# Layer-0 scatter one-hots: built on the Vector engine instead of copied by the Scalar engine, with the column numbers read from PSUM for most of the layer

A Trainium2 kernel in raw Bass, reviewed for correctness before it was run.

## The reference

~~~python
import numpy as np
import jax
import jax.numpy as jnp
def _softmax(x, axis=-1):
    return jax.nn.softmax(x, axis=axis)
def _gelu(x):
    return jax.nn.gelu(x, approximate=True)
def _silu(x):
    return jax.nn.silu(x)
def _sigmoid(x):
    return jax.nn.sigmoid(x)
def _layernorm(x, axis=-1, eps=1e-05):
    m = jnp.mean(x, axis=axis, keepdims=True)
    v = jnp.var(x, axis=axis, keepdims=True)
    return (x - m) / jnp.sqrt(v + eps)
def _scatter_add(tgt, idx, src, axis=0):
    return tgt.at[idx].add(src)
def _segment_sum(src, seg, n):
    return jax.ops.segment_sum(src, seg, n)
kernel_name = 'mk_gnn_resnorm_d2_gnn_r8_4248de'
def setup_inputs(seed: int=0):
    np.random.seed(seed)
    _w = jnp.asarray
    def _rec_inputs():
        import jax
        import jax.numpy as jnp
        _gk = jax.random.key(seed)
        x = -0.0001006 + 1 * jax.random.normal(jax.random.fold_in(_gk, 1), (12500, 48), jnp.float32)
        src = jax.random.randint(jax.random.fold_in(_gk, 2), (200000,), 0, 12500, jnp.int32)
        dst = jax.random.randint(jax.random.fold_in(_gk, 3), (200000,), 0, 12500, jnp.int32)
        _o = jnp.argsort(dst, stable=True)
        src = src[_o]
        dst = dst[_o]
        edge_attr_32 = 0.000189758 + 1.00013 * jax.random.normal(jax.random.fold_in(_gk, 12), (200000, 32), jnp.float32)
        edge_attr_48 = -4.21973e-05 + 0.999841 * jax.random.normal(jax.random.fold_in(_gk, 13), (200000, 48), jnp.float32)
        return (x, src, dst, edge_attr_32, edge_attr_48)
    x, src, dst, edge_attr_32, edge_attr_48 = _rec_inputs()
    def _L0_gnn_setup():
        import jax, jax.numpy as jnp
        import numpy as np
        N_NODES = 12500
        key = jax.random.key(seed)
        k1, k2, k3, k4, k5, k6 = jax.random.split(key, 6)
        node_dim, edge_dim, hidden = (48, 32, 128)
        E = 200000
        x = jax.random.normal(k1, (N_NODES, node_dim), dtype=jnp.float32)
        edge_index = jax.random.randint(k2, (2, E), 0, N_NODES, dtype=jnp.int64)
        edge_attr = jax.random.normal(k3, (E, edge_dim), dtype=jnp.float32)
        in_dim = 2 * node_dim + edge_dim
        s1 = 1.0 / np.sqrt(in_dim)
        s2 = 1.0 / np.sqrt(hidden)
        W1 = jax.random.uniform(k4, (in_dim, hidden), minval=-s1, maxval=s1, dtype=jnp.float32)
        b1 = jax.random.uniform(k5, (hidden,), minval=-s1, maxval=s1, dtype=jnp.float32)
        W2 = jax.random.uniform(k6, (hidden, node_dim), minval=-s2, maxval=s2, dtype=jnp.float32)
        b2 = jnp.zeros((node_dim,), dtype=jnp.float32)
        return {'x': x, 'edge_index': edge_index, 'edge_attr': edge_attr, 'W1': W1, 'b1': b1, 'W2': W2, 'b2': b2}
    _L0_gnn_all = _L0_gnn_setup()
    _L0_gnn_in = {k: v for k, v in _L0_gnn_all.items() if k in ('W1', 'b1', 'W2', 'b2')}
    del _L0_gnn_all
    def _L1_gnn_setup():
        import jax, jax.numpy as jnp
        import numpy as np
        N_NODES = 12500
        N_EDGES = 200000
        D_FEAT = 48
        key = jax.random.key(seed)
        k1, k2, k3, k4 = jax.random.split(key, 4)
        node_feat = jax.random.normal(k1, (N_NODES, D_FEAT), dtype=jnp.float32)
        edge_feat = jax.random.normal(k2, (N_EDGES, D_FEAT), dtype=jnp.float32)
        src = jax.random.randint(k3, (N_EDGES,), 0, N_NODES, dtype=jnp.int32)
        dst = jax.random.randint(k4, (N_EDGES,), 0, N_NODES, dtype=jnp.int32)
        eps = jnp.zeros((1,), dtype=jnp.float32)
        return {'node_feat': node_feat, 'edge_feat': edge_feat, 'src': src, 'dst': dst, 'eps': eps}
    _L1_gnn_all = _L1_gnn_setup()
    _L1_gnn_in = {k: v for k, v in _L1_gnn_all.items() if k in ('eps',)}
    del _L1_gnn_all
    return {'x': x, 'src': src, 'dst': dst, 'edge_attr_32': edge_attr_32, 'edge_attr_48': edge_attr_48, 'L0_gnn_W1': _L0_gnn_in['W1'], 'L0_gnn_b1': _L0_gnn_in['b1'], 'L0_gnn_W2': _L0_gnn_in['W2'], 'L0_gnn_b2': _L0_gnn_in['b2'], 'L1_gnn_eps': _L1_gnn_in['eps']}
def reference(x, src, dst, edge_attr_32, edge_attr_48, L0_gnn_W1, L0_gnn_b1, L0_gnn_W2, L0_gnn_b2, L1_gnn_eps):
    import jax
    import jax.numpy as jnp
    def _L0_gnn_ref(x, edge_index, edge_attr, W1, b1, W2, b2):
        import jax, jax.numpy as jnp
        import numpy as np
        N_NODES = 12500
        src, dst = (edge_index[0], edge_index[1])
        x_i = x[dst]
        x_j = x[src]
        tmp = jnp.concatenate([x_i, x_j, edge_attr], axis=1)
        h = jax.nn.relu(tmp @ W1 + b1)
        msg = h @ W2 + b2
        out = jax.ops.segment_sum(msg, dst, num_segments=N_NODES)
        return out
    def _L1_gnn_ref(node_feat, edge_feat, src, dst, eps):
        import jax, jax.numpy as jnp
        import numpy as np
        N_NODES = 12500
        N_EDGES = 200000
        D_FEAT = 48
        m = jax.nn.relu(node_feat[src] + edge_feat)
        neigh = jax.ops.segment_sum(m, dst, num_segments=N_NODES)
        return (1.0 + eps[0]) * node_feat + neigh
    edge_index = jnp.stack([src, dst])
    x = _layernorm(x + _L0_gnn_ref(x, edge_index, edge_attr_32, L0_gnn_W1, L0_gnn_b1, L0_gnn_W2, L0_gnn_b2), axis=-1)
    x = _layernorm(x + _L1_gnn_ref(x, edge_attr_48, src, dst, L1_gnn_eps), axis=-1)
    return x
_drawn_inputs = setup_inputs
def setup_inputs(seed=0):
    import zlib
    import numpy as np
    out = dict(_drawn_inputs(seed))
    spreads = {'L0_gnn_b2': (0.0, 0.1)}
    factors = {}
    for name, (base, spread) in spreads.items():
        noise = np.random.default_rng([zlib.crc32(name.encode()), seed]).standard_normal(out[name].shape)
        drawn = base * np.exp(spread * noise) if base else spread * noise
        out[name] = jnp.asarray(drawn.astype(out[name].dtype))
    for name, factor in factors.items():
        out[name] = (out[name] * factor).astype(out[name].dtype)
    return out
~~~

## The kernel before

This version passed the check below.

Parts that the change does not touch are left out, as marked.

~~~python
import math
from contextlib import ExitStack
import concourse.bass as bass
from concourse import mybir
F32 = mybir.dt.float32
F32R = mybir.dt.float32r
I32 = mybir.dt.int32
U32 = mybir.dt.uint32
ALU = mybir.AluOpType
ACT = mybir.ActivationFunctionType
AX = mybir.AxisListType
N = 12500
D = 48
DE = 32
H = 128
E = 200000
P = 128
TILES = 4
GE = P * TILES
UNROLL = 4
WIN = 48
GROUPS = -(-E // GE)
ITERS = -(-GROUPS // UNROLL)
LAST = GROUPS - 1 - (ITERS - 1) * UNROLL
SLOTS = ITERS * UNROLL
EPAD = SLOTS * GE
HALVES = SLOTS // 2
CHUNKS = 10
CN = N // CHUNKS
CB = 10
NP = CN // CB
PAIRS = SLOTS // 2
PARTS = 2
RING = 8
TALL = P // 2
SUMS = 2 * D + 1
MSGW = 100
HB = CB // 2
PIECES = 2 * CHUNKS
EARLY = CHUNKS - 1
NORM_ITER = ITERS - 1 - 2 * EARLY
ACCW = P * ITERS
XROWS = N + 1
TROWS = -(-(XROWS + P) // P) * P
NORM_EPS = 1e-5
PLACED = 3
BANKS = 4
SPLIT_X = 8
FIRST_PICK, LAST_PICK = SPLIT_X + PIECES // 4 + 1, 2 * ITERS - 3
SPLIT_X1 = LAST_PICK
LAST_HALVES = ((EARLY - 1, 1), (EARLY, 1))
ROUND = 1.5 * 2 ** 23
FIRST = 4
LISTED, SPLITS = 3, 4
SRC_AT = PIECES * HB * D - SLOTS * TILES
def plan(rates, last_group):
    picks, units, done, begun = [], {}, 0, None
    for s, rate in rates:
        units[s] = []
        for n in range(math.ceil(done), math.ceil(done + rate)):
            at, end = s + (n - done) / rate, s + (n + 1 - done) / rate
            if n % CHUNKS == 0:
                begun = at
            units[s].append((n // CHUNKS, n % CHUNKS))
            if n % CHUNKS == CHUNKS - 1:
                select = math.ceil(end - 0.38)
                picks.append((select + 1, math.floor(begun - 1.9), select))
        done += rate
    kept = [p for p in picks if p[0] <= last_group]
    return kept, {s: [(q, c) for q, c in u if q < len(kept)] for s, u in units.items()}
def thirds_of(products):
    n = len(products)
    return [n * k // 3 - 1 for k in (1, 2, 3)] if n >= 3 else []
def plan_pairs(first, last):
    picks, units = [], {}
    for s in range(first, last, 4):
        for begin, end in ((s, s), (s + 1, s + 1), (s + 2, s + 3)):
            if end >= last:
                continue
# ... lines 80 to 84 left out
AHEAD = 2
PLAN0, PRODUCTS0 = plan_pairs(FIRST_PICK, LAST_PICK)
PICK0_OF = {group: q for q, (group, _, _) in enumerate(PLAN0)}
PLAN, PRODUCTS = plan([(s, 10 if s < 0 else 8 if s < UNROLL * NORM_ITER else 7) for s in range(-AHEAD, GROUPS)], GROUPS - 1)
PICK_OF = {group: q for q, (group, _, _) in enumerate(PLAN)}
THIRDS0 = {u[k] for u in PRODUCTS0.values() for k in thirds_of(u)}
THIRDS = {u[k] for s, u in PRODUCTS.items() if s >= 0 for k in thirds_of(u)}
assert len(PICK_OF) == len(PLAN) and UNROLL * LISTED <= SLOTS and SLOTS % SPLITS == 0
assert CHUNKS * NP * CB == N and NP <= P and ACCW >= N and ITERS <= P and CB * D <= GE and WIN + D + DE == P
assert TROWS // P * D <= ACCW and UNROLL * GE <= SRC_AT
assert all(HB * D * (i - NORM_ITER + 1) <= SRC_AT + UNROLL * TILES * i for i in range(NORM_ITER, ITERS))
def build(nc, x, xT, src_tiles, dst_tiles, dst_groups, e32, e48, w1, w2, b1, b2, eps, ident, iota, center, normed,
          src_rows, src_columns, places, earlier, spare, out):
    ctx = ExitStack()
    with ctx:
        def sb(name, shape, dt=F32):
            return ctx.enter_context(nc.sbuf_tensor(name, shape, dt))
        def pb(name, shape, dt=F32):
            return ctx.enter_context(nc.psum_tensor(name, shape, dt))
        def sem(name):
            return ctx.enter_context(nc.semaphore(name))
        def sems(name, n):
            return [sem(f"{name}{k}") for k in range(n)]
        rows_dram = nc.dram_tensor("rows_dram", (SLOTS, P), F32, kind="Internal").ap()
        x1_dram = nc.dram_tensor("x1_dram", (N, D), F32, kind="Internal").ap()
        table = [nc.dram_tensor(f"table{n}_dram", (TROWS, D), F32, kind="Internal").ap() for n in range(2)]
        ident_sb = sb("ident_sb", [P, P])
        iota_sb = sb("iota_sb", [P, WIN])
        center0 = sb("center0", [SUMS, D])
        center1 = sb("center1", [SUMS, D])
# ... lines 115 to 134 left out
        idx = sb("idx", [P, 2, TILES], U32)
        edge = sb("edge", [P, RING, TILES, P])
        hot = sb("hot", [P, UNROLL, TILES, WIN], F32R)
        x_win = sb("x_win", [P, UNROLL, TALL])
        w_edge = sb("w_edge", [P, UNROLL, H])
# ... lines 140 to 165 left out
        var = sb("var", [NP, PIECES, HB])
        std = sb("std", [NP, PIECES, HB])
        rstd = sb("rstd", [NP, PIECES, HB])
        dst_idx = sb("dst_idx", [P, TILES], U32)
        dst_f = staged_sb[:, 2 * P:2 * P + TILES]
        w_full = sb("w_full", [P, H])
        earlier_sb = staged_sb[:, 0:P]
        spare_sb = sb("spare_sb", [P, 1])
        same = picked[:, :, :].rearrange("p f k -> p (f k)")[:, 0:P]
        same_earlier = picked[:, :, :].rearrange("p f k -> p (f k)")[:, P:2 * P]
        n_earlier = staged_sb[:, P + D:P + D + 1]
        to_spare = staged_sb[:, P + D + 1:P + D + 2]
        target = sb("target", [P, 1], U32)
        addend = staged_sb[:, P:P + D]
        ps_t = [pb(f"ps_t{k}", [P, GE]) for k in range(2)]
        ps_h = [pb(f"ps_h{k}", [H, GE]) for k in range(2)]
        ps_as = pb("ps_as", [P, H + 2 * WIN])
        ps_a = [ps_as[0:WIN, 0:H], ps_as[TALL:TALL + WIN, 0:H]]
        ps_s = [ps_as[0:SUMS, H + k * WIN:H + (k + 1) * WIN] for k in range(2)]
        ps_out = pb("ps_out", [P, 2 * TILES * D + CHUNKS])
        ps_m = ps_out[:, 0:2 * TILES * D].rearrange("p (g t f) -> p g t f", g=2, t=TILES)
        ps_iota = ps_out[:, 0:WIN]
        ps_places = ps_out[0:NP, 2 * TILES * D:]
        ps_nodes = pb("ps_nodes", [P, GE])
        ps_early = pb("ps_early", [P, CB * D])[:, :]
        ps_picked = [ps[:, 0:CB * D] for ps in (*ps_h, *ps_t)]
        ps_rows = ps_nodes[0:SLOTS // SPLITS, 0:SPLITS * P]
        ps_row, ps_merged = ps_t[1][:, 0:P], ps_h[1][:, 0:D]
        s_dst_g = sem("s_dst_g")
        s_dst_t = sem("s_dst_t")
        s_ident = sem("s_ident")
        s_normed = sem("s_normed")
        s_const = sem("s_const")
        s_set = sem("s_set")
        s_table = sem("s_table")
        s_spread = sem("s_spread")
        s_wide = sem("s_wide")
        s_windows = sem("s_windows")
        s_n_wide = sem("s_n_wide")
        s_known = sem("s_known")
        s_prologue = sem("s_prologue")
        s_general = sem("s_general")
        s_passed = sem("s_passed")
        s_xT = sem("s_xT")
        s_x = sem("s_x")
        s_x1 = sem("s_x1")
        s_out = sem("s_out")
        s_iota = sem("s_iota")
        s_first_src = sem("s_first_src")
        s_src = sem("s_src")
# ... lines 216 to 222 left out
        N_CONST = 17
        def layer_sems(n):
            per_slot = {"edges": 2 if n else RING // 2, "rows": RING, "row": PLACED, **({} if n else {"window": UNROLL})}
            counts = ("onehot", "awin", "stat", "trans", "edgeT", "pre", "h", "msgp", "sum", "high", "msg", "seg", "acc",
                      "parts", "zeroed", "places", "third", "ten", "picked", "staged", "nodes",
                      "resid", "square", "var", "std", "rstd", "norm")
# ... lines 229 to 248 left out
        def chunk_of(i):
            late = i - NORM_ITER
            return divmod(late, 2) if 0 <= late < 2 * EARLY else None
        def layer(body, tail):
            for g in range(GROUPS + tail):
                i, u = divmod(g, UNROLL)
                body(i, u, chunk_of(i), chunk_of(i - 1))
        def layer_by_pairs(body):
            for p in range(HALVES + 3):
                body(p)
        def pair(p):
            return [g for g in (2 * p, 2 * p + 1) if p >= 0 and g < GROUPS]
        def wait_for(eng, s, g):
            if g >= 0:
                eng.wait_ge(s, g + 1)
        def piece_at(p, back):
            if p - back == 2 * ITERS - 5:
                return EARLY - 1, 1
            late = (p - back) // 2 - NORM_ITER
            return divmod(late, 2) if (p - back) % 2 == 0 and 0 <= late < 2 * EARLY - 1 else None
        def is_group(i, u):
            return 0 <= i * UNROLL + u < GROUPS
        def number(piece, after=0):
            return piece[0] * 2 + (piece[1] + after)
        def gathered(S, g):
            return TILES - 1 if g in (PICK_OF if S is S1 else PICK0_OF) else TILES
        def landed(S, g):
            return 16 * sum(gathered(S, k) for k in range(g % RING, g + 1, RING))
        def turns(q):
            return q // PLACED + 1
        def groups_of(i):
            return range(LAST + 1 if last_iteration(i) else UNROLL)
        def first_iteration(i):
            return isinstance(i, int) and i == 0
        def last_iteration(i):
            return isinstance(i, int) and i == ITERS - 1
        def first_nodes(eng, held, name, i):
            fresh = [eng.alloc_register(f"{name}{i}_{u}") for u in range(UNROLL)]
            eng.load(fresh, base_row[0:1, i * UNROLL:(i + 1) * UNROLL])
            values = [eng.snap(r, donate=True).with_bounds(min_val=0, max_val=N - WIN) for r in fresh]
            for r in held:
                eng.free_register(r)
# ... lines 291 to 301 left out
        def nodes_in_psum(piece):
            bank = ps_early if piece in LAST_HALVES else ps_nodes
            return bank[0:NP, 0:HB * D].unsqueeze(1)
        def chunks_of(nodes):
# ... lines 306 to 315 left out
        def _(sp):
            def load_e32(done, half, slot):
                sp.dma_start(edge[:, slot:slot + 2, :, 2 * D:P].rearrange("p g t f -> p (g t) f"),
                             e32[bass.ds(half, 1), :, :].rearrange("a p (t f) -> (a p) t f", f=DE)).then_inc(done, 16)
            def load_e48(done, half, slot):
# ... lines 321 to 336 left out
            def loads0(p):
# ... lines 338 to 345 left out
                for q, (group, find, _) in enumerate(PLAN0):
                    if find == p:
                        load_row(S0, q, group)
                wait_for(sp, S0["trans"], 2 * p - RING + 1)
                load_e32(S0["edges"][p % (RING // 2)], p, 2 * p % RING)
                wait_for(sp, S0["awin"], p - 2)
                for g in pair(p):
                    sp.dma_start(x_win[0:D, g % UNROLL, 0:WIN], xT[:, bass.ds(starts[g % UNROLL], WIN)]).then_inc(S0["window"][g % UNROLL], 16)
                if p in (4, 6):
                    for k in range(CHUNKS // 2 * (p // 2 - 2), CHUNKS // 2 * (p // 2 - 1)):
# ... lines 356 to 423 left out
        def _(pool):
# ... lines 425 to 445 left out
            def gathers(S, rows_of, read, i):
                for u in groups_of(i):
                    g = i * UNROLL + u
                    if S is S1:
                        wait_for(pool, S[read], g - RING)
                    for t in range(gathered(S, g)):
                        if S is S0:
                            in_step(g, g % 2 * TILES + t)
                        else:
                            in_thirds(g, t)
                        gather(edge[:, g % RING, t, D:2 * D], rows_of, src_of(i, u, t), S["rows"][g % RING])
            pool.wait_ge(s_first_src, 16)
            gathers(S0, x, "trans", 0)
# ... lines 459 to 468 left out
            def general_layer(G, n):
                def steps(h):
                    for u in range(2):
# ... lines 472 to 474 left out
                        for t in range(TILES):
                            gather(edge[:, u, t, D:2 * D], x1_dram if n else x, idx[:, u, t:t + 1], G["rows"])
                            if n == 0:
                                gather(edge[:, u, t, 0:D], x, dst_idx[:, t:t + 1], G["rows"])
                        for t in range(TILES):
                            wait_count(pool, G["addend"], h, 2 * TILES, u * TILES + t + 1)
# ... lines 481 to 494 left out
        def _(act):
            act.dma_start(ident_sb[:, :], ident).then_inc(s_ident, 16)
            act.dma_start(normed_sb[:, :], normed).then_inc(s_normed, 16)
            for dst, src in ((iota_sb[:, :], iota), (w2_sb[:, :], w2), (b1_sb[:, :], b1),
                             (places_sb[:, :], places), (b2_sb[:, :], b2.to_broadcast([P, D])), (res_scale[:, :], eps.to_broadcast([P, 1])),
                             *((c[k * D:(k + 1) * D, :], center) for c in (center0, center1) for k in range(2)), (w_full[:, :], w1), (earlier_sb[:, :], earlier),
# ... lines 501 to 504 left out
            act.wait_ge(s_const, 16 * N_CONST)
            def squares(S, slot, centred):
                nc.scalar.activation(square[:, slot:slot + 1, :], centred, ACT.Square).then_inc(S["square"], 1)
            def deviations(S, c):
                act.wait_ge(S["var"], number(c, 1))
                nc.scalar.activation(one(std, c), one(var, c), ACT.Sqrt, bias=norm_eps[0:NP, :], scale=1.0 / D).then_inc(S["std"], 1)
            def squares_of_sums(n, S, c):
                act.wait_ge(S["resid" if n else "nodes"], number(c, 1))
                squares(S, c[1], one(resid, c) if n else nodes_in_psum(c))
            def stage(S, i, c):
                act.wait_ge(S["acc"], i * UNROLL)
                nc.scalar.activation(staged[:, :].unsqueeze(1), by_chunk(acc[0:SUMS, :])[:, bass.ds(c, 1), :], ACT.Copy).then_inc(S["staged"], 1)
            def steps0(p):
                for g in pair(p):
                    wait_for(act, S0["trans"], g)
                    nc.scalar.activation(edgeT[:, g % UNROLL, :], ps_t[g % 2][:, :], ACT.Copy).then_inc(S0["edgeT"], 1)
                for g in pair(p - 2):
                    wait_for(act, S0["msgp"], pair(p - 2)[-1])
                    nc.scalar.activation(msg[:, g % UNROLL, :, 0:D], ps_m[:, g % 2, :, :], ACT.Copy).then_inc(S0["high"], 1)
                if piece_at(p, 5) is not None:
                    deviations(S0, piece_at(p, 5))
                for g in pair(p - 1):
                    wait_for(act, S0["pre"], g)
                    nc.scalar.activation(hT[:, g % 2, :], ps_h[g % 2][:, :], ACT.Relu, bias=b1_sb[:, :]).then_inc(S0["h"], 1)
                for g in pair(p - 1):
                    nc.scalar.activation(hot[:, g % UNROLL, :, :], edge[:, g % RING, :, 0:WIN], ACT.Copy)
                c = piece_at(p, 3)
                if c is not None and c[1] == 0:
                    stage(S0, (p - 3) // 2, c[0])
                if piece_at(p, 4) is not None:
                    squares_of_sums(0, S0, piece_at(p, 4))
                if p == 2 * LISTED + 3:
                    act.wait_ge(s_turned, 1)
                    nc.scalar.activation(rows_sb, ps_rows, ACT.Copy).then_inc(s_rows, 1)
            def steps1(i, u, c, before):
                if before is not None and u == 1:
                    squares_of_sums(1, S1, before)
                if is_group(i, u):
                    wait_group(act, S1["sum"], i, u)
                    nc.scalar.activation(msg[:, u, :, 0:D], pre1[:, u, :, :], ACT.Relu).then_inc(S1["high"], 1)
                if c is not None and c[1] == 0 and u == 2:
                    stage(S1, i, c[0])
                if before is not None and u == 2:
                    deviations(S1, before)
            def windowed():
                for n, S in ((0, S0), (1, S1)):
                    if n == 0:
                        layer_by_pairs(steps0)
                        act.wait_ge(S0["msg"], GROUPS)
                        nc.scalar.activation(ps_iota, iota_sb[:, :], ACT.Copy).then_inc(s_iota, 1)
                    else:
                        layer(steps1, 0)
                    for h in range(2):
                        squares_of_sums(n, S, (EARLY, h))
                    for h in range(2):
                        deviations(S, (EARLY, h))
            def norm(S):
                for m in range(PIECES + 1):
                    if m < PIECES:
# ... lines 564 to 569 left out
            def general_steps0(h):
                for u in range(2):
                    wait_count(act, G0["trans"], h, 2, u + 1)
                    nc.scalar.activation(edgeT[:, 0, :], ps_t[0][:, :], ACT.Copy).then_inc(G0["edgeT"], 1)
                    wait_count(act, G0["pre"], h, 2, u + 1)
                    nc.scalar.activation(hT[:, 0, :], ps_h[0][:, :], ACT.Relu, bias=b1_sb[:, :]).then_inc(G0["h"], 1)
# ... lines 576 to 589 left out
        def _(pe):
# ... lines 591 to 598 left out
            def sum_messages(S, g):
# ... lines 600 to 602 left out
                for t in range(TILES):
                    last = nc.tensor.matmul(ps_s[g % 2], lhsT=msg[:, g % UNROLL, t, 0:SUMS], rhs=hot[:, g % UNROLL, t, :],
                                            start=(t == 0), stop=(t == TILES - 1))
                last.then_inc(S["seg"], 1)
# ... lines 607 to 618 left out
            def transposes(g):
                pe.wait_ge(S0["rows"][g % RING], landed(S0, g))
                for t in range(TILES):
                    if t == 1:
                        pe.wait_ge(S0["window"][g % UNROLL], 16 * (g // UNROLL) + 16)
                    last = nc.tensor.transpose(ps_t[g % 2][:, t * P:(t + 1) * P], edge[:, g % RING, t, :], ident_sb[:, :])
                last.then_inc(S0["trans"], 1)
            def edges_there(p):
                pe.wait_ge(S0["edges"][p % (RING // 2)], 16 * (p // (RING // 2)) + 16)
            def steps0(p):
                if pair(p):
                    if p < 3:
                        edges_there(p)
                    if not PRODUCTS0.get(p - 1):
                        wait_for(pe, S0["onehot"], pair(p)[-1])
                    wait_for(pe, S0["edgeT"], 2 * p - 1)
                    for g in pair(p):
                        transposes(g)
                    wait_for(pe, *((S0["stat"], 2 * p - 1) if p < 4 else (S0["acc"], 2 * p - 7)))
                    first = 2 * p % UNROLL
                    nc.tensor.matmul(ps_as[:, 0:H], lhsT=x_win[:, first:first + 2, :].rearrange("d g n -> d (g n)"), rhs=w_full[:, :],
                                     start=True, stop=True).then_inc(S0["awin"], 1)
                else:
                    wait_for(pe, S0["acc"], 2 * p - 7)
                for g in pair(p - 3):
                    sum_messages(S0, g)
                for g in pair(p - 2):
                    output_layer(g)
                if p >= 2 and pair(p + 1):
                    edges_there(p + 1)
                for g in pair(p - 1):
                    wait_for(pe, S0["edgeT"], g)
                    if p < 4:
# ... lines 652 to 658 left out
                if products:
                    wait_for(pe, S0["onehot"], pair(p + 1)[-1])
                pick_rows(S0, products[-1:], [ps_early])
                if p == 2 * LISTED + 2:
                    turn_places()
                c = piece_at(p, 4)
# ... lines 665 to 694 left out
            def to_nodes(S, sums, c):
                for k in range(HB):
                    first = c[1] * HB + k
                    last = nc.tensor.matmul(nodes_in_psum(c)[:, 0, k * D:(k + 1) * D], lhsT=sums[:, first:first + (NP - 1) * CB + 1:CB],
                                            rhs=(center0 if S is S0 else center1)[:, :], start=True, stop=True)
                last.then_inc(S["nodes"], 1)
            def last_to_nodes(S):
                pe.wait_ge(S["acc"], GROUPS)
                for h in range(2):
                    pe.wait_ge(S["resid" if S is S1 else "norm"], 2 * EARLY - 1 + h)
                    to_nodes(S, acc[0:SUMS, EARLY * CN:N], (EARLY, h))
            def windowed():
# ... lines 707 to 723 left out
            def general_steps0(h):
                for u in range(2):
                    pe.wait_ge(G0["edges"], h * 16 + 16)
                    wait_count(pe, G0["rows"], h, 64 * TILES, (u + 1) * 32 * TILES)
                    for t in range(TILES):
                        last = nc.tensor.transpose(ps_t[0][:, t * P:(t + 1) * P], edge[:, u, t, :], ident_sb[:, :])
                    last.then_inc(G0["trans"], 1)
                    wait_count(pe, G0["edgeT"], h, 2, u + 1)
# ... lines 732 to 746 left out
        def _(dve):
# ... lines 748 to 765 left out
            link(nc.vector.tensor_reduce(low[:, :], by_group, AX.X, ALU.min))
            link(nc.vector.tensor_scalar(base[:, :], low[:, :], float(N - WIN), None, ALU.min))
            dve.wait_ge(s_ident, 16)
            nc.vector.tensor_tensor(spread[:, :, :], ident_sb[0:ITERS, 0:ITERS].unsqueeze(2).to_broadcast([ITERS, ITERS, UNROLL]),
# ... lines 770 to 773 left out
            link(nc.vector.tensor_tensor(high[:, :], high[:, :], base[:, :], ALU.subtract))
            nc.vector.scalar_tensor_tensor(wide[:, :], high[:, :], float(WIN), late[:, :], ALU.is_ge, ALU.max).then_inc(s_wide, 1)
            dve.wait_ge(s_windows, 1)
            nc.vector.tensor_copy(base_row[:, :], ps_t[0][0:1, 0:SLOTS]).then_inc(s_known, 1)
# ... lines 778 to 789 left out
            def list_places(step):
# ... lines 791 to 798 left out
                elif step == 2:
                    link(nc.vector.tensor_scalar(col_rest[:, :], places, -ROUND, -float(CB), ALU.add, ALU.mult))
                else:
                    nc.vector.tensor_tensor(col_rest[:, :], col_rest[:, :], src_col, ALU.add).then_inc(s_listed, 1)
            def onehots(g, rows, numbers):
                return nc.vector.tensor_tensor(rows, numbers.unsqueeze(1).to_broadcast([P, TILES, WIN]),
                                               rel[:, g:g + 1, :].rearrange("p g t -> p (g t)").unsqueeze(2)
                                               .to_broadcast([P, TILES, WIN]), ALU.is_equal)
            starts, held = [], []
            def accumulate(S, g):
                if g % UNROLL == 0:
                    starts[:] = first_nodes(dve, held, S["acc"].name, g // UNROLL)
                first = starts[g % UNROLL]
                if S is S1 or g % 2 == 1:
                    wait_for(dve, S["acc"], g - 1)
                if S is S1 and g % 2 == 0:
                    wait_for(dve, S["seg"], min(g + 1, GROUPS - 1))
                nc.vector.tensor_tensor(acc[0:SUMS, bass.ds(first, WIN)], acc[0:SUMS, bass.ds(first, WIN)], ps_s[g % 2], ALU.add).then_inc(S["acc"], 1)
            def low_part(S, g):
                slot = g % UNROLL
                high = msg[:, slot, :, 0:D].bitcast(F32)
                if S is S0:
                    nc.vector.tensor_tensor(msg[:, slot, :, D:2 * D], ps_m[:, g % 2, :, :], high, ALU.subtract).then_inc(S["msg"], 1)
                else:
                    nc.vector.scalar_tensor_tensor(msg[:, slot, :, D:2 * D], pre1[:, slot, :, :], 0.0, high, ALU.max, ALU.subtract).then_inc(S["msg"], 1)
            def offset_messages(p):
                if pair(p):
                    wait_for(dve, S0["high"], pair(p)[-1])
                for q, (_, find, _) in enumerate(PLAN0):
                    if find == p + 2:
                        find_places(S0, q)
                for g in pair(p):
                    low_part(S0, g)
            def place_windows(p):
                if not pair(p - 3):
                    wait_for(dve, S0["awin"], p)
                for g in pair(p):
                    nc.vector.tensor_copy(w_edge[0:WIN, g % UNROLL, :], ps_a[g % 2]).then_inc(S0["stat"], 1)
            def zero_sums(read, c, pieces=1):
                dve.wait_ge(read, c * pieces + pieces)
                nc.vector.tensor_copy(by_chunk(acc[0:SUMS, :])[:, bass.ds(c, 1), :], zeros[0:SUMS, :].unsqueeze(1).to_broadcast([SUMS, 1, CN])).then_inc(S0["zeroed"], 1)
            def steps0(p):
                for q, (_, _, select) in enumerate(PLAN0):
                    if select == p:
                        select_rows(S0, PLAN0, q, [ps_early])
                if p == 3:
                    dve.wait_ge(s_xT, 16 * CHUNKS)
                if pair(p - 3):
                    wait_for(dve, S0["seg"], pair(p - 3)[-1])
                if pair(p):
                    place_windows(p)
                for g in pair(p - 3):
                    accumulate(S0, g)
                if 2 * LISTED <= p < 2 * LISTED + 2:
                    for step in range(2):
                        list_places(2 * (p - 2 * LISTED) + step)
                for g in pair(p + 1):
                    onehots(g, edge[:, g % RING, :, 0:WIN], iota_sb[:, :]).then_inc(S0["onehot"], 1)
                if p == 0:
                    nc.vector.memset(acc[0:SUMS, 0:N], 0.0).then_inc(s_set, 1)
                if piece_at(p, 6) is not None:
                    divide(S0, piece_at(p, 6), in_psum(piece_at(p, 6)), feats)
                offset_messages(p - 2)
                if SPLIT_X <= p < SPLIT_X + PIECES // 4:
                    dve.wait_ge(s_rows_x, 16 * CHUNKS)
                    for m in range(4 * (p - SPLIT_X), 4 * (p - SPLIT_X) + 4):
                        split(divmod(m, 2), 0)
                c = piece_at(p, 4)
                if c is not None and c[1] == 1:
                    zero_sums(S0["staged"], c[0])
                if piece_at(p, 5) is not None:
                    sum_squares(S0, piece_at(p, 5))
                for m in range(2 * EARLY):
                    if p == (2 * ITERS + 1 if m == 2 * EARLY - 1 else max(SPLIT_X1 + m // 5, 2 * (NORM_ITER + m) + 6)):
                        split(divmod(m, 2), PIECES)
            def find_places(S, q):
                dve.wait_ge(S["row"][q % PLACED], 16 * turns(q))
                nc.vector.tensor_tensor(at_place[:, q % PLACED, :, :], place_row[:, q % PLACED, :].unsqueeze(1).to_broadcast([NP, CHUNKS, P]),
                                        ps_places.unsqueeze(2).to_broadcast([NP, CHUNKS, P]), ALU.is_equal).then_inc(S["places"], 1)
            def select_rows(S, picks, q, banks):
                group = picks[q][0]
                dve.wait_ge(S["ten"], q + 1)
                nc.vector.scalar_tensor_tensor(picked[:, :, :].rearrange("p f k -> p k f"),
                                               iota_sb[:, 0:CB].unsqueeze(2).to_broadcast([P, CB, D]),
                                               col_rest[:, group:group + 1], banks[q % len(banks)].rearrange("p (k f) -> p k f", f=D),
                                               ALU.is_equal, ALU.mult).then_inc(S["picked"], 1)
                dve.wait_ge(S["picked"], 2 * q + 1)
                nc.vector.tensor_reduce(edge[:, group % RING, TILES - 1, D:2 * D], picked[:, :, :], AX.X, ALU.add).then_inc(S["picked"], 1)
            def picks_of_step(step):
                for q, (_, _, select) in enumerate(PLAN):
# ... lines 889 to 893 left out
            def steps1(i, u, c, before):
                if is_group(i, u):
# ... lines 896 to 899 left out
                    g = i * UNROLL + u
                    dve.wait_ge(S1["rows"][g % RING], landed(S1, g))
                    nc.vector.tensor_tensor(pre1[:, u, :, :], edge[:, g % RING, :, D:2 * D], e48_sb[:, u, :, :], ALU.add).then_inc(S1["sum"], 1)
                if is_group(i, u + 1):
                    onehots(g + 1, hot[:, (u + 1) % UNROLL, :, :], ps_iota)
                if u % 2 == 0:
                    for back in (2, 1):
# ... lines 907 to 928 left out
            def sum_squares(S, c):
                dve.wait_ge(S["square"], number(c, 1))
                nc.vector.tensor_reduce(flat(one(var, c)), as_nodes(square[:, c[1]:c[1] + 1, :]), AX.X, ALU.add).then_inc(S["var"], 1)
            def divide(S, c, centred, nodes):
                dve.wait_ge(S["std"], number(c, 1))
                nc.vector.reciprocal(one(rstd, c), one(std, c)).then_inc(S["rstd"], 1)
                dve.wait_ge(S["rstd"], number(c, 1))
                nc.vector.tensor_tensor(as_nodes(one(nodes, c)), centred, over_features(one(rstd, c)), ALU.mult).then_inc(S["norm"], 1)
            def in_psum(c):
                return as_nodes(nodes_in_psum(c))
            def in_resid(c):
                return as_nodes(one(resid, c))
            def split(c, done_before):
                x1, done = one(feats, c), S0["parts"]
                part = [x1_parts[:, bass.ds(c[0], 1), a, c[1] * HB * D:(c[1] + 1) * HB * D] for a in range(PARTS)]
                if done_before:
                    dve.wait_ge(S0["norm"], number(c, 1))
                nc.vector.tensor_scalar(part[0], x1, 0.0, None, ALU.add).then_inc(done, 1)
                dve.wait_ge(done, (done_before + number(c)) * PARTS + 1)
                nc.vector.tensor_tensor(part[1], x1, part[0].bitcast(F32), ALU.subtract).then_inc(done, 1)
            def windowed():
                for g in pair(0):
                    onehots(g, edge[:, g % RING, :, 0:WIN], iota_sb[:, :]).then_inc(S0["onehot"], 1)
                layer_by_pairs(steps0)
                dve.wait_ge(s_iota, 1)
                onehots(0, hot[:, 0, :, :], ps_iota)
                for h in range(2):
                    sum_squares(S0, (EARLY, h))
                for h in range(2):
                    divide(S0, (EARLY, h), in_psum((EARLY, h)), feats)
                picks_of_step(-4)
                for h in range(2):
                    split((EARLY, h), PIECES)
                picks_of_step(-3)
                picks_of_step(-2)
                zero_sums(S0["nodes"], EARLY, 2)
                picks_of_step(-1)
                dve.wait_ge(S0["zeroed"], CHUNKS)
                layer(steps1, 2)
                for h in range(2):
                    add_residual(S1, (EARLY, h))
                for h in range(2):
                    sum_squares(S1, (EARLY, h))
                for h in range(2):
                    divide(S1, (EARLY, h), in_resid((EARLY, h)), resid)
            def general_layer(G, S, n, link):
                per_half = [0]
                def steps(h):
                    count = [0]
# ... lines 978 to 981 left out
                    for u in range(2):
# ... lines 983 to 986 left out
                        if n == 0:
                            wait_count(dve, G["msgp"], h, 2, u + 1)
                            nc.vector.tensor_tensor(pre1[:, 1, :, :], ps_m[:, 0, :, :], b2_sb[:, :].unsqueeze(1).to_broadcast([P, TILES, D]),
                                                    ALU.add).then_inc(G["msg"], 1)
                        else:
                            dve.wait_ge(G["edges"], h * 16 + 16)
                            wait_count(dve, G["rows"], h, 32 * TILES, (u + 1) * 16 * TILES)
                            nc.vector.tensor_tensor(pre1[:, 0, :, :], edge[:, u, :, D:2 * D], e48_sb[:, u, :, :], ALU.add).then_inc(G["sum"], 1)
                        for t in range(TILES):
                            m = u * TILES + t
# ... lines 997 to 1009 left out
                def center(c):
                    r, f, m = one(resid, c), one(feats, c), one(mean, c)
                    if n == 0:
                        link(nc.vector.tensor_tensor(r, r, f, ALU.add))
                    else:
                        link(nc.vector.scalar_tensor_tensor(r, f, res_scale[0:NP, :], r, ALU.mult, ALU.add))
                    link(nc.vector.tensor_reduce(flat(m), as_nodes(r), AX.X, ALU.add))
# ... lines 1017 to 1021 left out
                for m in range(PIECES + 1):
# ... lines 1023 to 1025 left out
                    if m >= 1:
                        last = divmod(m - 1, 2)
                        divide(S, last, in_resid(last), resid if n else feats)
            def general():
                link = linked(s_general)
# ... lines 1031 to 1037 left out
def kernel(**inputs):
# ... lines 1039 to 1055 left out
    arrays = {
# ... lines 1057 to 1069 left out
        "iota": np.tile(np.arange(WIN, dtype=np.float32), (P, 1)),
        "center": (np.eye(D) - 1.0 / D).astype(np.float32),
        "normed": (np.clip((np.arange(ITERS) - NORM_ITER) // 2 + 1, 0, EARLY) * np.float32(CN)).astype(np.float32).reshape(ITERS, 1),
        "src_rows": padded_rows(np.ascontiguousarray(picked_src.T), PAIRS + 1, 0),
        "src_columns": picked_src,
# ... lines 1075 to 1079 left out
    args = [nc.dram_tensor(k, a.shape, mybir.dt.from_np(a.dtype), kind="ExternalInput").ap() for k, a in arrays.items()]
    out = nc.dram_tensor("out", (N, D), F32, kind="ExternalOutput").ap()
# ... lines 1082 to 1084 left out
~~~

## The change

In layer 0 the one-hot matrix `hot`, the moving operand of the message sum, was a Scalar engine copy of the one-hot in `edge`. The Vector engine now computes it directly with `onehots`, in the step that forms the low part of the messages, which takes one activation per group off the Scalar engine. For steps 12 to 157 the column numbers come from a PSUM copy, `ps_numbers`, in the bank `ps_nodes` that is idle then, so the comparison has one SBUF input instead of two. `s_iota` now counts two copies, one for each layer's PSUM numbers.

~~~diff
--- before.py
+++ after.py
@@ -51,8 +51,9 @@
 LAST_HALVES = ((EARLY - 1, 1), (EARLY, 1))
 ROUND = 1.5 * 2 ** 23
 FIRST = 4
 LISTED, SPLITS = 3, 4
+NUMBERED = 2 * LISTED + 6
 SRC_AT = PIECES * HB * D - SLOTS * TILES
 def plan(rates, last_group):
     picks, units, done, begun = [], {}, 0, None
     for s, rate in rates:
@@ -186,8 +187,9 @@
         ps_m = ps_out[:, 0:2 * TILES * D].rearrange("p (g t f) -> p g t f", g=2, t=TILES)
         ps_iota = ps_out[:, 0:WIN]
         ps_places = ps_out[0:NP, 2 * TILES * D:]
         ps_nodes = pb("ps_nodes", [P, GE])
+        ps_numbers = ps_nodes[:, 0:WIN]
         ps_early = pb("ps_early", [P, CB * D])[:, :]
         ps_picked = [ps[:, 0:CB * D] for ps in (*ps_h, *ps_t)]
         ps_rows = ps_nodes[0:SLOTS // SPLITS, 0:SPLITS * P]
         ps_row, ps_merged = ps_t[1][:, 0:P], ps_h[1][:, 0:D]
@@ -525,18 +527,17 @@
                     deviations(S0, piece_at(p, 5))
                 for g in pair(p - 1):
                     wait_for(act, S0["pre"], g)
                     nc.scalar.activation(hT[:, g % 2, :], ps_h[g % 2][:, :], ACT.Relu, bias=b1_sb[:, :]).then_inc(S0["h"], 1)
-                for g in pair(p - 1):
-                    nc.scalar.activation(hot[:, g % UNROLL, :, :], edge[:, g % RING, :, 0:WIN], ACT.Copy)
                 c = piece_at(p, 3)
                 if c is not None and c[1] == 0:
                     stage(S0, (p - 3) // 2, c[0])
                 if piece_at(p, 4) is not None:
                     squares_of_sums(0, S0, piece_at(p, 4))
                 if p == 2 * LISTED + 3:
                     act.wait_ge(s_turned, 1)
                     nc.scalar.activation(rows_sb, ps_rows, ACT.Copy).then_inc(s_rows, 1)
+                    nc.scalar.activation(ps_numbers, iota_sb[:, :], ACT.Copy).then_inc(s_iota, 1)
             def steps1(i, u, c, before):
                 if before is not None and u == 1:
                     squares_of_sums(1, S1, before)
                 if is_group(i, u):
@@ -820,9 +821,13 @@
                 if S is S0:
                     nc.vector.tensor_tensor(msg[:, slot, :, D:2 * D], ps_m[:, g % 2, :, :], high, ALU.subtract).then_inc(S["msg"], 1)
                 else:
                     nc.vector.scalar_tensor_tensor(msg[:, slot, :, D:2 * D], pre1[:, slot, :, :], 0.0, high, ALU.max, ALU.subtract).then_inc(S["msg"], 1)
-            def offset_messages(p):
+            def numbers0(p):
+                return ps_numbers if NUMBERED <= p < 2 * NORM_ITER else iota_sb[:, :]
+            def offset_messages(p, numbers):
+                for g in pair(p):
+                    onehots(g, hot[:, g % UNROLL, :, :], numbers)
                 if pair(p):
                     wait_for(dve, S0["high"], pair(p)[-1])
                 for q, (_, find, _) in enumerate(PLAN0):
                     if find == p + 2:
@@ -851,15 +856,17 @@
                     accumulate(S0, g)
                 if 2 * LISTED <= p < 2 * LISTED + 2:
                     for step in range(2):
                         list_places(2 * (p - 2 * LISTED) + step)
+                if p == NUMBERED:
+                    dve.wait_ge(s_iota, 1)
                 for g in pair(p + 1):
-                    onehots(g, edge[:, g % RING, :, 0:WIN], iota_sb[:, :]).then_inc(S0["onehot"], 1)
+                    onehots(g, edge[:, g % RING, :, 0:WIN], numbers0(p)).then_inc(S0["onehot"], 1)
                 if p == 0:
                     nc.vector.memset(acc[0:SUMS, 0:N], 0.0).then_inc(s_set, 1)
                 if piece_at(p, 6) is not None:
                     divide(S0, piece_at(p, 6), in_psum(piece_at(p, 6)), feats)
-                offset_messages(p - 2)
+                offset_messages(p - 2, numbers0(p))
                 if SPLIT_X <= p < SPLIT_X + PIECES // 4:
                     dve.wait_ge(s_rows_x, 16 * CHUNKS)
                     for m in range(4 * (p - SPLIT_X), 4 * (p - SPLIT_X) + 4):
                         split(divmod(m, 2), 0)
@@ -949,9 +956,9 @@
             def windowed():
                 for g in pair(0):
                     onehots(g, edge[:, g % RING, :, 0:WIN], iota_sb[:, :]).then_inc(S0["onehot"], 1)
                 layer_by_pairs(steps0)
-                dve.wait_ge(s_iota, 1)
+                dve.wait_ge(s_iota, 2)
                 onehots(0, hot[:, 0, :, :], ps_iota)
                 for h in range(2):
                     sum_squares(S0, (EARLY, h))
                 for h in range(2):
~~~

## The check

The check is the build for the chip, then a run in the instruction-level simulator with its race detector on. The run must end, and the outputs must be finite and agree with the reference within bounds. The ways it can end:

A. it passes
B. a data race: two accesses to the same memory (SBUF, PSUM or DRAM) that nothing orders, a PSUM bank conflict among them
C. a semaphore race: a wait that different increments can meet, or an increment or clear that is not ordered with a wait and can change what the wait sees
D. deadlock or hang: instructions wait on each other for ever, whether the build finds the cycle, the simulator stops, or the run times out
E. NaN or inf turns up in an output or on the way
F. wrong values: finite, but they differ from the reference by more than the check allows
G. a read of memory that was never written or still holds another tile's data, or an access out of bounds
H. the build refuses the kernel: no space, an operand or instruction that the hardware rules do not allow, or a check of the builder such as low-precision accumulation
I. the chip stops the program with an error

## The review, before the run

Constants: GROUPS = 391, ITERS = 98, HALVES = 196, NORM_ITER = 79, NUMBERED = 12. `numbers0` returns PSUM for p = 12..157.

**`ps_nodes` bank, the riskiest place.**
- The earlier use is `turn_places()` at tensor step 8. The Scalar engine waits `s_turned` at step 9, copies `ps_rows` out, then writes `ps_numbers` over columns 0:48.
- The tensor write is ordered before this write by `s_turned`.
- The read of `ps_rows` and the overwrite are consecutive on one in-order engine with no semaphore between them. This is write after read, not the read-after-write case that the Trainium skill's VectorE page measures as stale. It is the one pair that rests on program order alone.
- Vector reads start at p = 12 after `dve.wait_ge(s_iota, 1)`. All 128 partitions and 48 columns were written, so nothing unwritten is read.
- The next tensor write is `to_nodes`, for `piece_at(p, 4)`, first at p = 162. That step waits `S0["acc"]` for group 2p-7 = 317. Group 317 is in pair 158, accumulated in vector step 161, after the last PSUM-number read in step 157.
- Layer-0 picks use `[ps_early]`, so no shown tensor write or scalar access falls in this bank between. No bank conflict was found.

**`s_iota` counts.** Both increments come from the Scalar engine: step 9, and after `act.wait_ge(S0["msg"], GROUPS)`. The second cannot happen before the vector engine has passed p = 12, so the wait for 1 can only be met by the first. The wait before layer 1 was raised to 2, so it still covers `ps_iota`.

**Deadlock.** At p = 12 the vector engine has already waited `seg` of pair 9. That needs `msg`, hence `high`, of pair 9, which the Scalar engine produces in step 11. The new wait is therefore already satisfied. The new `onehots` calls add no other wait.

**`hot` slots (4 slots, two pairs).**
- Vector step p writes pair p-2, over pair p-4. The start of step p waits `seg` for `pair(p - 3)[-1]`, which covers pair p-4. For p = 2 and 3 the slots are fresh.
- The tensor engine reads pair p-2 in step p+1. The one-hots carry no increment, but both precede the pair's `low_part`, which increments `msg`. Layer 1 already publishes `hot` through a later vector increment in this way. The wait in `sum_messages` is left out, but its operand includes the low half, so it has to depend on `msg`.
- At the layer change, step 198 waits the `seg` of group 390, so `onehots(0, hot[:, 0, :, :], ps_iota)` writes a free slot.

**`edge` ring.** The removed copy was a reader with no increment, so no count changes. Dropping it only loosens the reuse of `edge[..., 0:WIN]`.

**Inputs and values.** `rel` is indexed by group and used again in layer 1, so it still holds pair p-2 when `hot` is built. The same comparison gives the same 0 or 1. `hot` stays F32R, written by `tensor_tensor` as in layer 1.

**Operand rules.** In the PSUM steps the comparison has one PSUM tensor input, which the PSUM page allows. Shapes match the existing `ps_iota` use. The scalar write to PSUM is fp32. `ps_numbers` is a view, so the eight banks are unchanged. `iota_sb` is loaded before `act.wait_ge(s_const, 16 * N_CONST)` passes.

**Least trust.** The scalar read of `ps_rows` followed directly by the write of `ps_numbers` in the same columns, and any use of `ps_nodes` in omitted tensor code between steps 9 and 157. The in-order engine closes the first. The named users of the bank, `ps_rows` and `nodes_in_psum`, close the second.

Chances: A 0.90, B 0.05, C 0.01, D 0.01, E 0.005, F 0.01, G 0.005, H 0.01, I 0.00.

Forecast: A.

## The result

The version failed with a data race.

~~~text
RaceCondition: Single-core race (core 0)
WRITE(ps_nodes) without proper synchronization with prior op READ(ps_nodes) which is Activation instruction #75, but this WRITE is only synchronized with Activation instructions through #68.
Prior Instruction I-15093 : ACT Activation wait:S[s_turned]>=1 out=[dt.float32@resid_sb_set:[[4800, 98], [1, 512]]] in=[dt.float32@ps_nodes_set:[[512, 98], [1, 512]], 0, 1, 0] func=ActivationFunctionType.Copy  update:S[s_rows]++1
Current Instruction I-15094 : ACT Activation out=[dt.float32@ps_nodes_set:[[512, 128], [1, 48]]] in=[dt.float32@iota_sb_set:[[48, 128], [1, 48]], 0, 1, 0] func=ActivationFunctionType.Copy  update:S[s_iota]++1
~~~

## The repair

A later version passed the same check. Against the failing version:

~~~diff
--- before.py
+++ after.py
@@ -530,18 +530,19 @@
                     nc.scalar.activation(hT[:, g % 2, :], ps_h[g % 2][:, :], ACT.Relu, bias=b1_sb[:, :]).then_inc(S0["h"], 1)
                 c = piece_at(p, 3)
                 if c is not None and c[1] == 0:
                     stage(S0, (p - 3) // 2, c[0])
                 if piece_at(p, 4) is not None:
                     squares_of_sums(0, S0, piece_at(p, 4))
                 if p == 2 * LISTED + 3:
                     act.wait_ge(s_turned, 1)
                     nc.scalar.activation(rows_sb, ps_rows, ACT.Copy).then_inc(s_rows, 1)
+                    act.wait_ge(s_rows, 1)
                     nc.scalar.activation(ps_numbers, iota_sb[:, :], ACT.Copy).then_inc(s_iota, 1)
             def steps1(i, u, c, before):
                 if before is not None and u == 1:
                     squares_of_sums(1, S1, before)
                 if is_group(i, u):
                     wait_group(act, S1["sum"], i, u)
                     nc.scalar.activation(msg[:, u, :, 0:D], pre1[:, u, :, :], ACT.Relu).then_inc(S1["high"], 1)
                 if c is not None and c[1] == 0 and u == 2:
                     stage(S1, i, c[0])
~~~

## Why

The fault is in the Scalar engine's branch `if p == 2 * LISTED + 3`, step 9 of `steps0`, where two activations stand next to each other:

`nc.scalar.activation(rows_sb, ps_rows, ACT.Copy).then_inc(s_rows, 1)`
`nc.scalar.activation(ps_numbers, iota_sb[:, :], ACT.Copy).then_inc(s_iota, 1)`

The first reads `ps_rows`. That is `ps_nodes[0:SLOTS // SPLITS, 0:SPLITS * P]`: 392 / 4 = 98 partitions and 4 × 128 = 512 columns, the shape in the tool's prior instruction. The second writes `ps_numbers`, which is `ps_nodes[:, 0:WIN]`: 128 partitions and 48 columns. They share 98 partitions × 48 columns.

The read carries `wait:S[s_turned]>=1` and an increment of `s_rows`. The write carries no wait. Nothing that the Scalar engine has waited for by then shows that the read is complete. The checker did not take the Scalar engine's issue order as an order between their memory accesses, so it reported a write after read with nothing between.

The numbers fit the code. Step 9 issues two `edgeT` copies (pair 9), two `msg` copies (pair 7), two `hT` activations (pair 8) and then the `ps_rows` copy, which makes seven. If each activation counts as one, the copy being #75 makes those six #69 to #74. Then #68 is the last activation of step 8, the `hT` of group 15.

That is where the engine's knowledge would end. Its last group wait in step 9 is `wait_for(act, S0["pre"], g)` for group 17. The tensor engine produces that after `output_layer` of pair 7, which consumes that `hT`. The wait inside `output_layer` is left out, so this reading of #68 is a match, not a proof.

The repair adds one line between the two activations:

`act.wait_ge(s_rows, 1)`

The `ps_rows` copy raises `s_rows` when it completes, so the write cannot start until the read has finished. This is a real order between the two accesses, so it removes the race itself and does more than silence the check. The later version passed, and in the printed diff this is the only changed line.

So the rest of the change did not have to be altered for the check to pass. `NUMBERED`, `numbers0`, the `onehots` into `hot`, the waits for 1 and 2 on `s_iota` and the removal of the Scalar engine's copy into `hot` are all untouched by the repair.

Not settled: whether the failing version would have produced wrong values, since the run stopped at the race. The other waiters on `s_rows` are also not shown.

## On a chip

Nothing shown measures this case on a chip: the Trainium skill's ScalarE page says that back-to-back ACTIVATEs overlap by about 93 ns, and the stale results measured on the VectorE page are reads after writes. The copy reads the shared columns 0 to 47 first of its 512, so harm looks unlikely, but that is inference from the access patterns; if it did occur, `rows_sb` would receive column numbers in place of row data.

## The review in hindsight

The review found the exact pair, said that no semaphore stood between the two, named it first of two points of least trust, and still forecast a pass with 0.05 on a race.

The step that went wrong is "The in-order engine closes the first." It assumed, without checking, that in-order issue on one engine orders a write after a read. The support offered, "This is write after read, not the read-after-write case", shows only that the skill page did not measure this case; it does not show that anything orders it.

The code gave a warning before any run. The kernel puts a wait on its own semaphore between dependent neighbours on one engine, as in `dve.wait_ge(S["rstd"], number(c, 1))` after the `reciprocal` and `dve.wait_ge(S["picked"], 2 * q + 1)` inside `select_rows`. Both of those are reads after writes, so they do not by themselves decide a write after read. Here the read already raised `s_rows`, yet no line waited for it before the overwrite. The review's own remark, "It is the one pair that rests on program order alone", marked this pair as lacking a line that orders it.

The review's remaining findings on this change agree with the repaired version's pass.

## What to carry to other kernels

When a change reuses a PSUM or SBUF region right after its last read, look for a semaphore wait between the read and the new write, even if one engine does both. The race detector counted these two back-to-back activations on one engine as unordered, although the pair is a write after read. If the reader already increments a semaphore, check that the writer waits for that count before the overwrite and that no other increment can meet the wait. Treat a pair of Scalar engine accesses found to rest on program order alone as open until a line that orders it is found.
